# A change to a kernel

A Trainium2 kernel in raw Bass. Each change is traced through the code before it is run; then its result is given, and at the end why.

## The inputs

From the reference program:

~~~python
kernel_name = 'mk_recurrent_d2_jaxref_r8_8f3f67'
~~~

The reference program's inputs, by name, type and shape:

~~~text
L0_attn_w: float32 [4, 512, 128]
L0_attn_Wq: float32 [128, 128]
L0_attn_Wk: float32 [128, 128]
L0_attn_Wv: float32 [128, 128]
L0_attn_Wr: float32 [128, 128]
L0_attn_u_bias: float32 [16, 8]
L0_attn_v_bias: float32 [16, 8]
L0_ffn_w_gate: int32 [384, 128]
L0_ffn_w_up: int32 [384, 128]
L0_ffn_w_down: int32 [128, 384]
L1_attn_Wqkv: float32 [384, 128]
L1_attn_bqkv: float32 [384]
L1_attn_Wproj: float32 [128, 128]
L1_attn_bproj: float32 [128]
L1_ffn_Wr: float32 [128, 8]
L1_ffn_Wi: float32 [8, 128, 128]
L1_ffn_Wo: float32 [8, 128, 128]
~~~

## The kernel

This version passes the check below. Parts that the changes do not touch are left out, as marked.

~~~python
from contextlib import ExitStack
import numpy as np
import concourse.bass as bass
from concourse import mybir
from concourse.alu_op_type import AluOpType as ALU
ACT = mybir.ActivationFunctionType
AX = mybir.AxisListType
F32 = mybir.dt.float32
BF16 = mybir.dt.bfloat16
F16 = mybir.dt.float16
I32 = mybir.dt.int32
P = 128
NB, L, D = 4, 512, 128
H, DH = 16, 8
TPB = L // P
T = NB * TPB
HID = 384
E_CNT, TOPK = 8, 2
SCALE = 1.0 / float(np.sqrt(np.float32(DH)))
DEQ = 1.0 / 127.0
EPS = 1e-5
BIG = 1e30
# ... lines 23 to 28 stand in the diff
WIDE = L + P
WQ, WV, WK, WG, WU, WD, WI, WP, WQKV = 0, 1, 2, 3, 6, 9, 12, 20, 21
WBLOCKS = 24
QKVR = 3 * D + E_CNT
QK_DVE, PV_DVE = 2, 1
MOE_DVE = 4
def tables():
# ... lines 36 to 56 left out
    last = np.zeros((P, T), np.float32)
    last[P - 1, TPB - 1::TPB] = BIG
    small = np.concatenate([np.eye(P, dtype=np.float32), tri, last], 1)
    def halves(a):
        hi = a.astype(np.float16)
        return np.stack([hi, (a - hi.astype(np.float64)).astype(np.float16)], 2)
    return {
        "c_small": small,
# ... lines 65 to 68 left out
def build(nc, w, Wq, Wk, Wv, Wr, u_bias, v_bias, w_gate, w_up, w_down,
          Wqkv, bqkv, Wproj, bproj, Wr1, Wi, Wo, c_small, c_waves, c_rot, c_mask, out):
    ctx = ExitStack()
    with ctx:
        def sb(name, shape, dt=F32):
# ... lines 74 to 83 stand in the diff
        xnT = sb("xnT", [P, NB * L + 1])
        stats = sb("stats", [P, T, 6])
        mean_var = sb("mean_var", [P, T, 2])
        rstd = sb("rstd", [P, T])
        w_nat = sb("w_nat", [P, WBLOCKS, D])
        w_int = sb("w_int", [P, 9, D], I32)
        wT = sb("wT", [P, WBLOCKS * D + E_CNT])
        wo1 = sb("wo1", [P, E_CNT, D])
        wr_nat = sb("wr_nat", [P, 2, D])
        wr_s = sb("wr_s", [P, SPLITS, 2 * D], BF16)
        small = sb("small", [P, P + E_CNT * E_CNT + T])
        ident = small[:, 0:P]
        tri = small[:, P:P + E_CNT * E_CNT]
        last_key = small[:, P + E_CNT * E_CNT:]
        waves = sb("waves", [P, 2, 2, L], F16)
        rot = sb("rot", [P, 2, L])
        mask = sb("mask", [P, TPB, WIDE])
        ub_col = sb("ub_col", [P, 1])
        vb_col = sb("vb_col", [P, 1])
        ub_row = sb("ub_row", [P, D])
        b_row = sb("b_row", [P, QKVR + D])
        arena = sb("arena", [P, 3 * NB * SPLITS * L // 2])
        parts = arena[:, :].bitcast(BF16).rearrange("p (a b s n) -> p a b s n", a=3, b=NB, s=SPLITS)
# ... lines 107 to 113 stand in the diff
        scale_in = sb("scale_in", [P, 1])
        scale_neg = sb("scale_neg", [P, 1])
        ones = sb("ones", [P, P])
        v_next = sb("v_next", [P, T, D])
        neg_s = sb("neg_s", [P, H, T])
        shift = sb("shift", [P, H, T])
        ffn = sb("ffn", [P, T, D])
        o_all = sb("o_all", [P, T, H, DH + 1])
# ... lines 122 to 124 left out
        wr_st = sb("wr_st", [ROWS, H, 2 * D], BF16)
        work = sb("work", [P, 7680])
        def area(at, *shape):
            n = int(np.prod(shape))
            names = "abcd"[:len(shape)]
            return work[:, at:at + n].rearrange(f"p ({' '.join(names)}) -> p {' '.join(names)}",
                                                **dict(zip(names, shape)))
# ... lines 132 to 140 left out
        def B(i):
            return bank[i // 2][:, i % 2, :]
        in_x = [sem(f"in_x{i}") for i in range(2)]
        in_w0, in_wint, in_w1, in_small, in_tab, in_bias, in_b1 = (
            sem(n) for n in ("in_w0", "in_wint", "in_w1", "in_small", "in_tab", "in_bias", "in_b1"))
        block = ctx.enter_context(nc.Block())
        S = {}
# ... lines 148 to 151 left out
        names = ["cast", "g_sum", "norm_in", "norm", "reach_in", "reach", "sigma", "v_split", "hi_done", "dve_self", "sd", "xn_ready", "turned_a", "evac_v", "evac_a", "proj", "part1", "part_done",
                 "scr", "wr_done", "init", "tok", "vt", "qk", "neg", "gu", "th", "hT", "down", "th2", "ffn_ready",
                 "g_done", "g_rot", "g_ready", "scored", "maxed", "shifted", "exped", "merged", "turned", "evaced",
# ... lines 155 to 161 stand in the diff
        ldqv = [sem(f"ldqv{i}") for i in range(2)]
# ... lines 163 to 183 stand in the diff
        e1 = work[:, 256:256 + H * T]
        den = area(512, T, H)
        num = area(768, TPB, NB, D)
        sc = area(2816, TPB, NB, NB * H)
        pr = area(3840, TPB, NB, NB * H)
        smax = area(4864, TPB, NB * H)
        ssum = area(5120, TPB, NB * H)
        gate = area(5376, TPB, NB, E_CNT)
        rank = area(5504, TPB, NB * E_CNT)
        rsum = area(5632, TPB, NB)
        lg = area(5648, TPB, NB, E_CNT)
        gt = area(5776, NB, E_CNT * E_CNT)
        eq = area(6032, NB, E_CNT * E_CNT)
        gated = area(6288, 2, (E_CNT - MOE_DVE) * D)
        offset = sb("offset", [P, T])
# ... lines 199 to 218 left out
        BIASES = QKVR + D
        bias_room = w_int[:, :, :].rearrange("p a n -> p (a n)").bitcast(BF16)
        bias_split = [bias_room[:, k * BIASES:(k + 1) * BIASES] for k in range(SPLITS)]
        bias_rows = bias_room[:, SPLITS * BIASES:(SPLITS + 1) * BIASES]
        ones_rows = bias_room[:, (SPLITS + 1) * BIASES:(SPLITS + 1) * BIASES + P]
        @block.sync
        def _(sp):
            sp.dma_start(x[:, 0:8, :], xr[:, 0:8, :]).then_inc(in_x[0], 16)
            sp.dma_start(w_nat[:, WQ, :], Wq).then_inc(in_w0, 16)
            sp.dma_start(w_nat[:, WV, :], Wv).then_inc(in_w0, 16)
            sp.dma_start(w_nat[:, WK, :], Wk).then_inc(in_w0, 16)
            sp.dma_start(wr_nat[:, 0, :], Wr).then_inc(in_w0, 16)
            sp.dma_start(x[:, 8:16, :], xr[:, 8:16, :]).then_inc(in_x[1], 16)
            sp.dma_start(waves[:, :, :], c_waves).then_inc(in_tab, 16)
            sp.dma_start(rot[:, :, :], c_rot).then_inc(in_tab, 16)
            sp.dma_start(mask[:, :, :], c_mask).then_inc(in_tab, 16)
            sp.dma_start(w_nat[:, WI:WI + E_CNT, :], Wi.rearrange("e d h -> d e h")).then_inc(in_w1, 16)
            sp.dma_start(w_nat[:, WP, :], Wproj).then_inc(in_w1, 16)
            sp.dma_start(w_nat[:, WQKV:WQKV + 3, :], Wqkv.rearrange("(k p) c -> p k c", p=P)).then_inc(in_w1, 16)
# ... lines 238 to 245 stand in the diff
                for r in range(SPLITS):
                    rows = slice(r * SPLITS * DH, (r + 1) * SPLITS * DH)
                    sp.dma_start(qv_st[rows, b % 2, :], piece(qv_parts, h, b, 0, 3)).then_inc(ldqv[b % 2], 16)
            def load_quk(h, b, base):
                if base is not None:
                    sp.wait_ge(S["scored"], base)
                for r in range(SPLITS):
# ... lines 253 to 263 stand in the diff
                    load_quk(0, b - 1, 4 * (b - 2) if b >= 3 else None)
            with sp.Fori(1, H) as h:
                for b in range(NB):
# ... lines 267 to 272 left out
            for i in range(TPB):
                sp.wait_ge(S["fin"], i + 1)
                sp.dma_start(group(outr, i), group(x, i)).then_inc(S["stored"], 16)
            sp.wait_ge(S["stored"], 16 * TPB)
        @block.gpsimd
        def _(pool):
            pool.memset(eps_col[:, :], EPS).then_inc(S["init"], 1)
            pool.memset(b_row[:, 3 * D:QKVR], 0.0).then_inc(S["init"], 1)
            pool.memset(xnT[:, NB * L:], 0.0).then_inc(S["init"], 1)
            pool.memset(ones[:, :], 1.0).then_inc(S["init"], 1)
# ... lines 283 to 305 stand in the diff
                    pool.wait_ge(S["scored"], free)
                cols = slice(half * 256, half * 256 + 256)
                pool.tensor_tensor(g_sum[:, half, :], turned_g[:, half, 0:256], turned_g[:, half, 256:512],
                                   ALU.add).then_inc(S["g_sum"], 1)
                pool.tensor_tensor(g_sb[:, par, 0, cols], turned_g[:, half, 0:256], turned_g[:, half, 256:512],
                                   ALU.add).then_inc(S["g_sum"], 1)
                pool.wait_ge(S["g_sum"], 2 * n + 2)
                pool.tensor_tensor(g_sb[:, par, 1, cols], g_sum[:, half, :], g_sb[:, par, 0, cols],
                                   ALU.subtract).then_inc(S["g_ready"], 1)
            def merge(U, i):
                pool.wait_ge(S["exped"], U + 1)
                cols = slice(i * P, i * P + P)
                pool.tensor_tensor(prob[:, i, cols], prob[:, i, cols], prob[:, i, L:WIDE],
                                   ALU.add).then_inc(S["merged"], 1)
            def head(h, first, last):
                for b in range(NB):
                    for i in range(TPB):
                        ahead = {1: 1, 3: 2}.get(i)
                        if ahead and not (last and b + ahead >= NB):
# ... lines 325 to 348 stand in the diff
            rotate(1, 0, 1, None)
            rotate(2, 1, 0, None)
            head(0, True, False)
# ... lines 352 to 356 left out
            for i in range(TPB):
                if i == 2:
                    pool.wait_ge(S["den"], 1)
                    for j in (2, 3):
                        f = group(ffn, j).rearrange("p n (h d) -> p n h d", h=H)
                        pool.tensor_tensor(f, f, group(den, j).unsqueeze(3).to_broadcast([P, NB, H, DH]), ALU.mult)\
                            .then_inc(S["gate_over"], 1)
                pool.tensor_tensor(num[:, i].rearrange("p n (h d) -> p n h d", h=H),
                                   group(v_next, i).rearrange("p n (h d) -> p n h d", h=H),
                                   group(e1v, i).unsqueeze(3).to_broadcast([P, NB, H, DH]), ALU.mult).then_inc(S["next_share"], 1)
# ... lines 367 to 377 left out
            def expert_sums(i, tiles):
# ... lines 379 to 384 left out
                    pool.tensor_tensor(num[:, i, n, :], tmp[:, 0:D], tmp[:, D:2 * D], ALU.add).then_inc(S["moe_part"], 1)
                if tiles[-1] == NB - 1:
                    pool.wait_ge(S["moe_part"], NB * i + NB)
                    pool.wait_ge(S["moe_own"], NB * i + NB)
                    pool.tensor_tensor(group(moe, i), group(moe, i), num[:, i], ALU.add).then_inc(S["moes"], 1)
# ... lines 390 to 402 left out
            expert_sums(2, second)
            value_products(7, 3)
            expert_sums(3, first)
# ... lines 406 to 451 stand in the diff
                    act.wait_ge(S["pvd"], U - 3)
                act.activation(probT[:, u % 4, 0, :], B(4 + u % 2), ACT.Copy, scale=P_TOP).then_inc(S["hi_done"], 1)
            def head(h, first):
                for b in range(NB):
                    for i in range(TPB):
# ... lines 457 to 463 left out
                        bias = shift[:, h, u:u + 1] if isinstance(h, int) else shift[:, bass.ds(h, 1), u:u + 1]
                        act.activation(prob[:, i, :], s_sb[:, i, :], ACT.Exp, bias=bias,
                                       scale=scale_in[:, 0:1]).then_inc(S["exped"], 1)
# ... lines 467 to 519 left out
            def moe_tanh(i):
                act.wait_ge(S["moes"], i + 1)
                act.activation(th_moe[:, i, :].rearrange("p (n c) -> p n c", n=NB), group(moe, i), ACT.Tanh,
                               scale=0.5).then_inc(S["gth"], 1)
# ... lines 524 to 540 left out
            qkv_out(3)
            first, second = (0, 1), (2, 3)
            gate_experts(0, first)
# ... lines 544 to 558 stand in the diff
        @block.vector
        def _(dve):
            c = [0]
            def link(ins):
# ... lines 563 to 579 stand in the diff
                                          op0=ALU.mult, op1=ALU.max))
# ... lines 581 to 586 stand in the diff
            link(dve.tensor_scalar(scale_neg[:, :], sigma[:, :], -SCALE, None, ALU.mult))
            link(dve.reciprocal(sigma[:, :], sigma[:, :]))
# ... lines 589 to 648 stand in the diff
            link(dve.tensor_scalar(s_next, s_next, scale_neg[:, 0:1], None, ALU.mult))
# ... lines 650 to 667 stand in the diff
                    dve.wait_ge(S["g_ready"], n - 1)
                dve.tensor_tensor(turned_g[:, half, :], B(6), rot[:, half, :], ALU.mult).then_inc(S["g_rot"], 1)
            def o_evacuate(h, b, n):
                dve.wait_ge(S["pvd"], 4 * n + 4)
                dst = o_all[:, 4 * b:4 * b + 4, h, :] if isinstance(h, int) else o_all[:, 4 * b:4 * b + 4, bass.ds(h, 1), :]
                src = B(7)[:, 0:4 * VW].rearrange("p (i s d) -> p i d s", i=4, s=SPLITS)
                if not isinstance(h, int):
                    dst = dst.rearrange("p i a d -> p i (a d)")
                dve.tensor_reduce(dst, src, AX.X, ALU.add).then_inc(S["o_evac"], 1)
            def low_half(U, u):
                dve.wait_ge(S["hi_done"], U + 1)
                dve.scalar_tensor_tensor(out=probT[:, u % 4, 1, :], in0=B(4 + u % 2), scalar=P_TOP, in1=probT[:, u % 4, 0, :],
                                         op0=ALU.mult, op1=ALU.subtract).then_inc(S["evaced"], 1)
# ... lines 681 to 777 left out
                dve.scalar_tensor_tensor(out=o, in0=m, scalar=-1.0, in1=r, op0=ALU.mult, op1=ALU.mult).then_inc(S["offset"], 1)
# ... lines 779 to 892 left out
            experts(3, second)
            result1(2)
# ... lines 895 to 956 stand in the diff
                cols = slice(half * 256, half * 256 + 256)
                wr = wr_st[:, h, :] if isinstance(h, int) else wr_st[:, bass.ds(h, 1), :].rearrange("p a n -> p (a n)")
                pe.matmul(B(6)[:, 0:256], wr[:, 0:D], qv_st[:, par, cols], start=True, stop=True)
                pe.matmul(B(6)[:, 256:512], wr[:, D:2 * D], qv_st[:, par, cols], start=True, stop=True)\
                    .then_inc(S["g_done"], 1)
            def scores(U, par, spar, i, first):
# ... lines 963 to 969 left out
                for n, (pg, pw) in enumerate(((0, 0), (0, 1), (1, 0))):
                    g_low = g_sb[:, spar, pg, i * P:(i + 1) * P]
                    g_up = g_sb[:, spar, pg, i * P + 1:(i + 1) * P + 1]
                    done = n == 2
# ... lines 974 to 978 left out
            def transpose(U, par, i, first):
                pe.wait_ge(S["merged"], U + 1)
                if not first:
                    pe.wait_ge(S["evaced"], U - 1)
                for c in range(TPB):
                    ins = pe.transpose(B(4 + par)[:, c * P:(c + 1) * P], prob[:, i, c * P:(c + 1) * P], ident)
                ins.then_inc(S["turned"], 1)
# ... lines 986 to 1020 left out
            pe.wait_ge(S["ffn_ready"], NB)
            pe.wait_ge(in_tab, 48)
# ... lines 1023 to 1028 stand in the diff
            turn(2, 0, 1, 0, False)
            head(0, True, False)
            with pe.Fori(1, H - 1) as h:
# ... lines 1032 to 1040 left out
            for n in range(2):
                for j in range(4):
                    e = 4 * n + j
                    ins = pe.matmul(B(n)[:, j * D:(j + 1) * D], wT[:, (WI + e) * D:(WI + e + 1) * D], wo1[:, e, :],
# ... lines 1045 to 1144 left out
~~~

## The check

Each version is built for the chip and then run in the instruction-level simulator with its race detector on. The run must end, and the outputs must be finite and agree with the reference within bounds. A version can fail by a data race, a semaphore race, a deadlock, NaN or inf, wrong values, a read of memory that it has not written, or a refusal by the build. The simulator fills memory that was never written with NaN and refuses most reads of bytes that still belong to an earlier tile.

## Change 1, to the kernel above

~~~diff
--- before.py
+++ after.py
@@ -23,6 +23,7 @@
 G_TOP = 2.0 ** 14
 P_TOP = 2.0 ** 12
 SPLITS = 3
+SLOTS = 2 * SPLITS - 1
 VW = SPLITS * (DH + 1)
 ROWS = SPLITS * SPLITS * DH
 T_LAG, LOW_LAG, V_LAG = 4, 5, 6
@@ -74,10 +75,10 @@
             return ctx.enter_context(nc.sbuf_tensor(name, shape, dt))
         def sem(name):
             return ctx.enter_context(nc.semaphore(name))
-        qv_parts = nc.dram_tensor("qv_parts", (H, NB, SPLITS, DH, L), BF16, kind="Internal").ap()
-        qu_parts = nc.dram_tensor("qu_parts", (H, NB, SPLITS, DH, L), BF16, kind="Internal").ap()
-        k_parts = nc.dram_tensor("k_parts", (H, NB, 5, DH, L), BF16, kind="Internal").ap()
-        wr_parts = nc.dram_tensor("wr_parts", (H, 5, DH, 2 * D), BF16, kind="Internal").ap()
+        qv_parts = nc.dram_tensor("qv_parts", (NB, H, DH, SPLITS, L), BF16, kind="Internal").ap()
+        qu_parts = nc.dram_tensor("qu_parts", (NB, H, DH, SPLITS, L), BF16, kind="Internal").ap()
+        k_parts = nc.dram_tensor("k_parts", (NB, H, DH, SLOTS, L), BF16, kind="Internal").ap()
+        wr_parts = nc.dram_tensor("wr_parts", (DH, SLOTS, H, 2 * D), BF16, kind="Internal").ap()
         x = sb("x", [P, T, D])
         eps_col = sb("eps_col", [P, 1])
         xn = sb("xn", [P, T, D])
@@ -107,7 +108,6 @@
         qkv = arena[:, 0:T * QKVR].rearrange("p (t c) -> p t c", t=T)
         rest = sb("rest", [P, 2, L])
         v_parts = sb("v_parts", [P, T, H, VW], BF16)
-        v_now = sb("v_now", [P, 2, D])
         norms = sb("norms", [P, 2])
         reach = sb("reach", [P, 1])
         sigma = sb("sigma", [P, 1])
@@ -155,7 +155,8 @@
                  "pvd", "o_evac", "e1_in", "e1", "x2_ready", "sd2", "xn2", "turned_b", "evac_b", "qkvd", "qkvb",
                  "wcd", "wcb", "moed", "moes", "lmax", "lexp", "pmax", "pexp", "attn", "attnT", "attnTs", "pj",
                  "res", "gth", "fin", "stored", "pool_order", "bias_rows", "next_share", "product_used", "product", "probs",
-                 "den", "gate_over", "gated", "moe_own", "moe_part", "offset", "gate"]
+                 "den", "gate_over", "gated", "moe_own", "moe_part", "offset", "gate", "swap", "wr_split", "part2", "part3", "rest", "x_high", "x_low", "v_out", "v_moved", "aggr",
+                 "turned_w", "evac_w", "w16", "q_u", "hg"]
         for n in names:
             s_(n)
         ld = [sem(f"ld{i}") for i in range(2)]
@@ -163,21 +164,23 @@
         ld_wr = sem("ld_wr")
         xr = w.rearrange("b (i p) c -> p (b i) c", p=P)
         outr = out.rearrange("b (i p) c -> p (b i) c", p=P)
-        fills_a = [(0, "w", 0)] + [(i, "x", i - 1) for i in range(1, 5)] + [(i, "w", i - 4) for i in range(5, 10)]
-        dve_fills = [f for f, _, _ in fills_a if f % 2 == 1]
-        act_fills = [f for f, _, _ in fills_a if f % 2 == 0]
-        def after_a(eng, f):
-            if f % 2:
+        FILLS = 5
+        dve_fills, act_fills = (1, 3), (0, 2, 4)
+        def after_fill(eng, f):
+            if f in dve_fills:
                 eng.wait_ge(S["evac_v"], dve_fills.index(f) + 1)
             else:
                 eng.wait_ge(S["evac_a"], act_fills.index(f) + 1)
         prod0 = area(0, T, D)
-        tq = area(2048, 2, D)
         s_next = work[:, 2304:2560]
         th = area(2560, 3, L)
-        hg = area(4096, 2, L)
-        hTt = area(5120, 3, L)
+        q_u = area(2048, 2, D)
+        hg = [area(4096, L), area(4096 + L, L), rest[:, 0, :]]
+        hidden = [area(5120, 3, L), area(0, 3, L)]
         th2 = area(6656, 2, L)
+        x16 = xn[:, :, :].rearrange("p t c -> p (t c)").bitcast(F16).rearrange("p (s n) -> p s n", s=2)
+        w16 = w_nat[:, WG:WG + 3, :].rearrange("p a c -> p (a c)").bitcast(F16)
+        v_all = o_all[:, :, :, :].rearrange("p t h d -> p (t h d)")[:, 0:T * D].rearrange("p (t c) -> p t c", t=T)
         def group(a, i):
             return a[:, i::TPB]
         e1d = work[:, 0:H * T]
@@ -238,8 +241,8 @@
             sp.dma_start(wT[:, WBLOCKS * D:], Wr1).then_inc(in_w1, 16)
             sp.dma_start(wo1[:, :, :], Wo.rearrange("e h d -> h e d")).then_inc(in_w1, 16)
             def piece(scr, h, b, lo, hi):
-                at = scr[h:h + 1, b] if isinstance(h, int) else scr[bass.ds(h, 1), b]
-                return at[:, lo:hi].rearrange("a s d n -> (a s d) n")
+                at = scr[b, h:h + 1] if isinstance(h, int) else scr[b, bass.ds(h, 1)]
+                return at[:, :, lo:hi].rearrange("a d s n -> (a d) s n")
             def load_qv(h, b, base):
                 if base is not None:
                     sp.wait_ge(S["g_done"], base)
@@ -253,11 +256,26 @@
                     rows = slice(r * SPLITS * DH, (r + 1) * SPLITS * DH)
                     sp.dma_start(qu_st[rows, b % 2, :], piece(qu_parts, h, b, 0, 3)).then_inc(ld[b % 2], 16)
                     sp.dma_start(k_st[rows, b % 2, :], piece(k_parts, h, b, r, r + 3)).then_inc(ld[b % 2], 16)
-            sp.wait_ge(S["wr_done"], 16 * 5)
+            sp.wait_ge(S["wr_split"], 1)
+            for s in range(SLOTS):
+                sp.dma_start(wr_parts[:, s].rearrange("d h n -> h d n"), wr_s[:, s % 3, :]).then_inc(S["wr_done"], 16)
+            for b in range(NB):
+                for kind, scr in enumerate((qv_parts, qu_parts, k_parts)):
+                    sp.wait_ge(S["part3"], 3 * b + kind + 1)
+                    sp.dma_start(scr[b].rearrange("h d s n -> (h d) s n")[:, 0:SPLITS],
+                                 parts[:, kind, b]).then_inc(S["scr"], 16)
+                sp.dma_start(k_parts[b].rearrange("h d s n -> (h d) s n")[:, SPLITS:],
+                             parts[:, 2, b, 0:SPLITS - 1]).then_inc(S["scr"], 16)
+            sp.wait_ge(S["wr_done"], 16 * SLOTS)
             for r in range(SPLITS):
                 rows = slice(r * SPLITS * DH, (r + 1) * SPLITS * DH)
-                sp.dma_start(wr_st[rows, :, :], wr_parts[:, r:r + 3].rearrange("h s d n -> (s d) h n")).then_inc(ld_wr, 16)
-            sp.wait_ge(S["scr"], 16 * NB * 11)
+                sp.dma_start(wr_st[rows, :, :].rearrange("a h n -> a (h n)"),
+                             wr_parts[:, r:r + 3].rearrange("d s h n -> d s (h n)")).then_inc(ld_wr, 16)
+            sp.wait_ge(S["v_out"], T)
+            sp.dma_start(v_next[0:P - 1, :, :], v_all[1:P, :, :]).then_inc(S["v_moved"], 16)
+            sp.dma_start(v_next[P - 1:P, 0:T - 1, :], v_all[0:1, 1:T, :]).then_inc(S["v_moved"], 16)
+            sp.dma_start(v_next[P - 1:P, T - 1, :], v_all[0:1, 0, :]).then_inc(S["v_moved"], 16)
+            sp.wait_ge(S["scr"], 16 * NB * 4)
             for b in range(NB):
                 load_qv(0, b, 2 * (b - 1) if b >= 2 else None)
                 if b >= 1:
@@ -283,23 +301,59 @@
             pool.memset(v_parts[:, :, :, DH:DH + 1], 1.0).then_inc(S["init"], 1)
             pool.memset(v_parts[:, :, :, 2 * DH + 1:2 * DH + 2], 0.0).then_inc(S["init"], 1)
             pool.memset(v_parts[:, :, :, 3 * DH + 2:], 0.0).then_inc(S["init"], 1)
-            pool.dma_start(small[:, :], c_small).then_inc(in_small, 16)
-            pool.dma_start(w_int[:, 0:3, :], w_gate.rearrange("(k p) c -> p k c", p=P)).then_inc(in_wint, 16)
-            pool.dma_start(w_int[:, 3:6, :], w_up.rearrange("(k p) c -> p k c", p=P)).then_inc(in_wint, 16)
-            pool.dma_start(w_int[:, 6:9, :], w_down.rearrange("d (k h) -> d k h", k=3)).then_inc(in_wint, 16)
-            pool.dma_start(ub_col[:, :], u_bias.rearrange("h (d o) -> (h d) o", o=1)).then_inc(in_bias, 16)
-            pool.dma_start(vb_col[:, :], v_bias.rearrange("h (d o) -> (h d) o", o=1)).then_inc(in_bias, 16)
-            pool.dma_start(ub_row[:, :], u_bias.rearrange("h d -> (h d)").partition_broadcast(P)).then_inc(in_bias, 16)
             pool.dma_start(b_row[:, 0:3 * D], bqkv.partition_broadcast(P)).then_inc(in_b1, 16)
             pool.dma_start(b_row[:, QKVR:], bproj.partition_broadcast(P)).then_inc(in_b1, 16)
-            pool.wait_ge(S["part_done"], 1)
-            for s in range(5):
-                pool.dma_start(wr_parts[:, s], wr_s[:, s % 3, :]).then_inc(S["wr_done"], 16)
+            order = [0]
+            def done(ins):
+                order[0] += 1
+                ins.then_inc(S["pool_order"], 1)
+                pool.wait_ge(S["pool_order"], order[0])
+            pool.wait_ge(in_w0, 64)
+            pair = wr_nat[:, 0, :].rearrange("p (k two) -> p k two", two=2)
+            swap = wr_nat[:, 1, :].rearrange("p (k two) -> p k two", two=2)
+            pool.wait_ge(S["norm_in"], 2)
+            pool.tensor_copy(swap[:, :, 0], pair[:, :, 1]).then_inc(S["swap"], 1)
+            pool.tensor_copy(swap[:, :, 1], pair[:, :, 0]).then_inc(S["swap"], 1)
+            pool.wait_ge(S["swap"], 2)
+            both = wr_nat[:, :, :].rearrange("p a c -> p (a c)")
+            done(pool.tensor_copy(wr_s[:, 0, :], both))
+            done(pool.tensor_tensor(both, both, wr_s[:, 0, :], ALU.subtract))
+            done(pool.tensor_copy(wr_s[:, 1, :], both))
+            pool.tensor_tensor(wr_s[:, 2, :], both, wr_s[:, 1, :], ALU.subtract).then_inc(S["wr_split"], 1)
+            pool.wait_ge(in_wint, 48)
+            for k in range(3):
+                pool.tensor_copy(w_nat[:, WG + 3 * k:WG + 3 * k + 3, :], w_int[:, 3 * k:3 * k + 3, :]).then_inc(S["cast"], 1)
+            pool.wait_ge(in_b1, 32)
+            pool.wait_ge(S["init"], 7)
+            pool.wait_ge(S["cast"], 3)
+            zero = ones_rows
+            done(pool.memset(bias_rows, 0.0))
+            done(pool.memset(zero, 0.0))
+            for k in range(SPLITS):
+                zeros = zero[:, 0:1].to_broadcast([P, BIASES])
+                done(pool.tensor_tensor(bias_split[k], b_row[:, :], zeros, ALU.add))
+                if k < SPLITS - 1:
+                    done(pool.tensor_tensor(b_row[:, :], b_row[:, :], bias_split[k], ALU.subtract))
+                row = slice(32 * k, 32 * k + 1)
+                done(pool.tensor_tensor(bias_rows[row, :], bias_split[k][row, :], zeros[row, :], ALU.add))
+            pool.memset(ones_rows, 1.0).then_inc(S["bias_rows"], 1)
             for b in range(NB):
-                for kind, (scr, n) in enumerate(((qv_parts, 3), (qu_parts, 3), (k_parts, 5))):
-                    pool.wait_ge(S["part_done"], 2 + 3 * b + kind)
-                    for s in range(n):
-                        pool.dma_start(scr[:, b, s], parts[:, kind, b, s % 3, :]).then_inc(S["scr"], 16)
+                cols = slice(b * L, (b + 1) * L)
+                pool.wait_ge(S["x_high"], b + 1)
+                pool.tensor_tensor(x16[:, 1, cols], xnT[:, cols], x16[:, 0, cols], ALU.subtract).then_inc(S["x_low"], 1)
+            for n in range(3 * NB):
+                pool.wait_ge(S["part2"], n + 1)
+                pool.tensor_tensor(parts[:, n % 3, n // 3, 2, :], rest[:, n % 2, :], parts[:, n % 3, n // 3, 1, :],
+                                   ALU.subtract).then_inc(S["part3"], 1)
+            pool.wait_ge(S["v_moved"], 48)
+            for b in range(NB):
+                ts = slice(TPB * b, TPB * b + TPB)
+                vn = v_all[:, ts, :].rearrange("p t (h d) -> p t h d", h=H)
+                v1, v2, v3 = (v_parts[:, ts, :, (DH + 1) * k:(DH + 1) * k + DH] for k in range(3))
+                done(pool.tensor_copy(v1, vn))
+                done(pool.tensor_tensor(vn, vn, v1, ALU.subtract))
+                done(pool.tensor_copy(v2, vn))
+                pool.tensor_tensor(v3, vn, v2, ALU.subtract).then_inc(S["v_split"], 1)
             def rotate(n, par, half, free):
                 pool.wait_ge(S["g_rot"], n + 1)
                 if free is not None:
@@ -325,24 +379,6 @@
                             free = None if first and b + ahead < 2 else h * 16 + 4 * (b + ahead - 1)
                             rotate(h * 8 + 2 * (b + ahead) + (i == 1), (b + ahead) % 2, int(i == 1), free)
                         merge(h * 16 + 4 * b + i, i)
-            order = [0]
-            def done(ins):
-                order[0] += 1
-                ins.then_inc(S["pool_order"], 1)
-                pool.wait_ge(S["pool_order"], order[0])
-            pool.wait_ge(in_b1, 32)
-            pool.wait_ge(S["cast"], 3)
-            zero = ones_rows
-            done(pool.memset(bias_rows, 0.0))
-            done(pool.memset(zero, 0.0))
-            for k in range(SPLITS):
-                zeros = zero[:, 0:1].to_broadcast([P, BIASES])
-                done(pool.tensor_tensor(bias_split[k], b_row[:, :], zeros, ALU.add))
-                if k < SPLITS - 1:
-                    done(pool.tensor_tensor(b_row[:, :], b_row[:, :], bias_split[k], ALU.subtract))
-                row = slice(32 * k, 32 * k + 1)
-                done(pool.tensor_tensor(bias_rows[row, :], bias_split[k][row, :], zeros[row, :], ALU.add))
-            pool.memset(ones_rows, 1.0).then_inc(S["bias_rows"], 1)
             pool.wait_ge(S["ffn_ready"], NB)
             pool.memset(g_sb[:, :, :, L:], 0.0).then_inc(S["init"], 1)
             rotate(0, 0, 0, None)
@@ -406,46 +442,72 @@
             expert_sums(3, second)
         @block.scalar
         def _(act):
+            act.dma_start(small[:, :], c_small).then_inc(in_small, 16)
+            act.dma_start(vb_col[:, :], v_bias.rearrange("h (d o) -> (h d) o", o=1)).then_inc(in_bias, 16)
+            act.dma_start(ub_col[:, :], u_bias.rearrange("h (d o) -> (h d) o", o=1)).then_inc(in_bias, 16)
+            act.dma_start(ub_row[:, :], u_bias.rearrange("h d -> (h d)").partition_broadcast(P)).then_inc(in_bias, 16)
+            act.dma_start(w_int[:, 0:3, :], w_gate.rearrange("(k p) c -> p k c", p=P)).then_inc(in_wint, 16)
+            act.dma_start(w_int[:, 3:6, :], w_up.rearrange("(k p) c -> p k c", p=P)).then_inc(in_wint, 16)
+            act.dma_start(w_int[:, 6:9, :], w_down.rearrange("d (k h) -> d k h", k=3)).then_inc(in_wint, 16)
             act.wait_ge(S["init"], 7)
             act.wait_ge(S["norm_in"], 2)
             act.activation(norms[:, :], norms[:, :], ACT.Sqrt).then_inc(S["norm"], 1)
-            act.wait_ge(S["dve_self"], 2 * T)
+            act.wait_ge(S["aggr"], T)
             act.activation(rstd[:, :], mean_var[:, :, 1], ACT.Sqrt, bias=eps_col[:, 0:1]).then_inc(S["sd"], 1)
-            for f, what, n in fills_a:
-                if f % 2 == 0:
-                    act.wait_ge(S["turned_a"], f + 1)
-                    dst = wT[:, n * 512:(n + 1) * 512] if what == "w" else xnT[:, n * 512:(n + 1) * 512]
-                    act.activation(dst, B(f % 8), ACT.Copy).then_inc(S["evac_a"], 1)
-            act.wait_ge(in_w0, 64)
-            act.wait_ge(S["cast"], 5)
-            act.activation(wr_s[:, 0, :], wr_nat[:, :, :], ACT.Copy).then_inc(S["part1"], 1)
+            for f in act_fills:
+                act.wait_ge(S["turned_a"], f + 1)
+                dst = wT[:, 0:L] if f == 0 else xnT[:, (f - 1) * L:f * L]
+                act.activation(dst, B(f), ACT.Copy).then_inc(S["evac_a"], 1)
+            for b in range(NB):
+                cols = slice(b * L, (b + 1) * L)
+                after_fill(act, b + 1)
+                act.wait_ge(S["turned_a"], FILLS)
+                act.activation(x16[:, 0, cols], xnT[:, cols], ACT.Copy).then_inc(S["x_high"], 1)
+            def part1(n):
+                b, kind = n // 3, n % 3
+                act.wait_ge(S["proj"], 2 * b + (1 if kind < 2 else 2))
+                src = B(2 * b + (kind == 2))
+                if kind < 2:
+                    act.activation(parts[:, kind, b, 0, :], src, ACT.Identity,
+                                   bias=(vb_col, ub_col)[kind][:, 0:1]).then_inc(S["part1"], 1)
+                else:
+                    act.activation(parts[:, kind, b, 0, :], src, ACT.Copy).then_inc(S["part1"], 1)
+            def part2(n):
+                act.wait_ge(S["rest"], n + 1)
+                act.activation(parts[:, n % 3, n // 3, 1, :], rest[:, n % 2, :], ACT.Copy).then_inc(S["part2"], 1)
             act.wait_ge(S["sigma"], 1)
-            for b in range(NB):
-                for kind in range(3):
-                    act.wait_ge(S["proj"], 2 * b + (1 if kind < 2 else 2))
-                    src = B(2 * b + (kind == 2))
-                    if kind < 2:
-                        act.activation(parts[:, kind, b, 0, :], src, ACT.Identity,
-                                       bias=(vb_col, ub_col)[kind][:, 0:1]).then_inc(S["part1"], 1)
-                    else:
-                        act.activation(parts[:, kind, b, 0, :], src, ACT.Copy).then_inc(S["part1"], 1)
+            part1(0)
+            for n in range(1, 3 * NB):
+                part1(n)
+                part2(n - 1)
+            part2(3 * NB - 1)
+            for k in range(2):
+                act.wait_ge(S["turned_w"], k + 1)
+                act.activation(wT[:, (k + 1) * L:(k + 2) * L], B(k), ACT.Copy).then_inc(S["evac_w"], 1)
+            act.wait_ge(S["evac_w"], 2)
+            act.activation(w16, wT[:, WG * D:(WG + 6) * D], ACT.Copy).then_inc(S["w16"], 1)
             for t in range(T):
                 act.wait_ge(S["tok"], t + 1)
-                if t >= 2:
-                    act.wait_ge(S["v_split"], t - 1)
-                act.activation(v_now[:, t % 2, :], B(t % 8)[:, 128:256], ACT.Copy).then_inc(S["vt"], 1)
-                act.activation(v_next[:, t, :], B(t % 8)[:, 256:384], ACT.Copy).then_inc(S["vt"], 1)
-            for b in range(NB):
-                for k in range(3):
-                    j = 3 * b + k
-                    act.wait_ge(S["gu"], j + 1)
-                    if j >= 3:
-                        act.wait_ge(S["hT"], j - 2)
-                    act.activation(th[:, j % 3, :], B(2 * k), ACT.Tanh, scale=DEQ / 2).then_inc(S["th"], 1)
+                act.wait_ge(S["neg"], t + 1)
+                act.activation(v_all[:, t, :], B(2 + t % 6)[:, D:2 * D], ACT.Copy).then_inc(S["v_out"], 1)
+            for k in range(2, 5):
+                act.wait_ge(S["turned_w"], k + 1)
+                act.activation(wT[:, (k + 1) * L:(k + 2) * L], B(6 + k % 2), ACT.Copy).then_inc(S["evac_w"], 1)
+            def gate_tanh(j):
+                act.wait_ge(S["gu"], j + 1)
+                if j >= 3:
+                    act.wait_ge(S["hT"], j - 2)
+                act.activation(th[:, j % 3, :], B(2 * (j % 3)), ACT.Tanh, scale=DEQ / 2).then_inc(S["th"], 1)
+            def out_tanh(b):
                 act.wait_ge(S["down"], b + 1)
                 if b >= 2:
                     act.wait_ge(S["ffn_ready"], b - 1)
                 act.activation(th2[:, b % 2, :], B(6 + b % 2), ACT.Tanh, scale=DEQ ** 3 / 4).then_inc(S["th2"], 1)
+            for j in range(3 * NB):
+                gate_tanh(j)
+                if j >= 5 and j % 3 == 2:
+                    out_tanh(j // 3 - 1)
+            out_tanh(NB - 1)
             def high_half(U, u, first):
                 act.wait_ge(S["turned"], U + 1)
                 if not first:
@@ -544,15 +606,15 @@
             score_exp(1)
             gate_experts(0, second)
             for i in range(2, TPB):
-                moe_tanh(i - 2)
                 router_exp(i)
                 attnT_out(i - 2)
                 gate_experts(i - 1, first)
+                moe_tanh(i - 2)
                 score_exp(i)
                 gate_experts(i - 1, second)
-            moe_tanh(2)
             attnT_out(2)
             gate_experts(3, first)
+            moe_tanh(2)
             gate_experts(3, second)
             moe_tanh(3)
             attnT_out(3)
@@ -563,17 +625,23 @@
                 c[0] += 1
                 ins.then_inc(S["qk"], 1)
                 dve.wait_ge(S["qk"], c[0])
-            dve.wait_ge(in_w0, 64)
-            for k, src in enumerate((w_nat[:, WQ, :], wr_nat[:, 0, :])):
-                dve.tensor_tensor_reduce(rest[:, k, 0:D], src, src, 1.0, 0.0, ALU.mult, ALU.add, norms[:, k:k + 1])\
-                    .then_inc(S["norm_in"], 1)
-            for half in range(2):
-                dve.wait_ge(in_x[half], 16)
-                for t in range(8 * half, 8 * half + 8):
-                    dve.bn_stats(stats[:, t, :], x[:, t, :]).then_inc(S["dve_self"], 1)
+            dve.wait_ge(in_x[0], 16)
             for t in range(T):
-                dve.wait_ge(S["dve_self"], T)
-                dve.bn_aggr(mean_var[:, t, :], stats[:, t, :]).then_inc(S["dve_self"], 1)
+                if t == 8:
+                    dve.wait_ge(in_w0, 64)
+                    for k, src in enumerate((w_nat[:, WQ, :], wr_nat[:, 0, :])):
+                        dve.tensor_tensor_reduce(rest[:, k, 0:D], src, src, 1.0, 0.0, ALU.mult, ALU.add,
+                                                 norms[:, k:k + 1]).then_inc(S["norm_in"], 1)
+                    dve.wait_ge(in_x[1], 16)
+                dve.bn_stats(stats[:, t, :], x[:, t, :]).then_inc(S["dve_self"], 1)
+            for t in range(T):
+                dve.wait_ge(S["dve_self"], t + 1)
+                dve.bn_aggr(mean_var[:, t, :], stats[:, t, :]).then_inc(S["aggr"], 1)
+            dve.wait_ge(S["sd"], 1)
+            link(dve.reciprocal(rstd[:, :], rstd[:, :]))
+            for t in range(T):
+                dve.tensor_scalar(xn[:, t, :], x[:, t, :], mean_var[:, t, 0:1], rstd[:, t:t + 1],
+                                  ALU.subtract, ALU.mult).then_inc(S["xn_ready"], 1)
             dve.wait_ge(in_bias, 48)
             dve.wait_ge(S["norm"], 1)
             link(dve.scalar_tensor_tensor(out=reach[:, :], in0=vb_col[:, :], scalar=-1.0, in1=vb_col[:, :],
@@ -581,6 +649,10 @@
             link(dve.scalar_tensor_tensor(out=reach[:, :], in0=norms[:, 0:1], scalar=float(np.sqrt(D)), in1=reach[:, :],
                                           op0=ALU.mult, op1=ALU.add))
             dve.tensor_tensor(reach[:, :], reach[:, :], norms[:, 1:2], ALU.mult).then_inc(S["reach_in"], 1)
+            def fill_out(f):
+                dve.wait_ge(S["turned_a"], f + 1)
+                dve.tensor_copy(xnT[:, (f - 1) * L:f * L], B(f)).then_inc(S["evac_v"], 1)
+            fill_out(dve_fills[0])
             dve.wait_ge(S["reach"], 1)
             link(dve.tensor_scalar(sigma[:, :], B(7)[:, 0:1], 4.0, 1.0 / G_TOP, ALU.max, ALU.mult))
             link(dve.tensor_scalar(scale_in[:, :], sigma[:, :], SCALE, None, ALU.mult))
@@ -589,60 +661,28 @@
             link(dve.tensor_scalar(ub_row[:, :], ub_row[:, :], sigma[:, 0:1], None, ALU.mult))
             link(dve.tensor_tensor(ub_col[:, :], ub_col[:, :], sigma[:, :], ALU.mult))
             link(dve.tensor_tensor(vb_col[:, :], vb_col[:, :], sigma[:, :], ALU.mult))
-            dve.wait_ge(in_wint, 48)
-            for k in range(3):
-                dve.tensor_copy(w_nat[:, WG + 3 * k:WG + 3 * k + 3, :], w_int[:, 3 * k:3 * k + 3, :]).then_inc(S["cast"], 1)
-            dve.wait_ge(in_w0, 64)
-            pair = wr_nat[:, 0, :].rearrange("p (k two) -> p k two", two=2)
-            swap = wr_nat[:, 1, :].rearrange("p (k two) -> p k two", two=2)
-            dve.tensor_copy(swap[:, :, 0], pair[:, :, 1]).then_inc(S["cast"], 1)
-            dve.tensor_copy(swap[:, :, 1], pair[:, :, 0]).then_inc(S["cast"], 1)
-            dve.wait_ge(S["sd"], 1)
-            dve.reciprocal(rstd[:, :], rstd[:, :]).then_inc(S["dve_self"], 1)
-            dve.wait_ge(S["dve_self"], 2 * T + 1)
-            for t in range(T):
-                dve.tensor_scalar(xn[:, t, :], x[:, t, :], mean_var[:, t, 0:1], rstd[:, t:t + 1],
-                                  ALU.subtract, ALU.mult).then_inc(S["xn_ready"], 1)
-            for f, what, n in fills_a:
-                if f % 2 == 1:
-                    dve.wait_ge(S["turned_a"], f + 1)
-                    dst = wT[:, n * 512:(n + 1) * 512] if what == "w" else xnT[:, n * 512:(n + 1) * 512]
-                    dve.tensor_copy(dst, B(f % 8)).then_inc(S["evac_v"], 1)
             dve.wait_ge(S["evac_a"], 1)
             link(dve.tensor_scalar(wT[:, WQ * D:(WQ + 1) * D], wT[:, WQ * D:(WQ + 1) * D], sigma[:, 0:1], None, ALU.mult))
             dve.sem_inc(S["sigma"], 1)
-            dve.wait_ge(S["part1"], 1)
-            r = rest[:, 0, 0:2 * D]
-            link(dve.tensor_tensor(r, wr_nat[:, :, :].rearrange("p a c -> p (a c)"), wr_s[:, 0, :], ALU.subtract))
-            link(dve.tensor_copy(wr_s[:, 1, :], r))
-            dve.tensor_tensor(wr_s[:, 2, :], r, wr_s[:, 1, :], ALU.subtract).then_inc(S["part_done"], 1)
-            dve.wait_ge(in_bias, 48)
-            for b in range(NB):
-                for kind in range(3):
-                    n = 1 + 3 * b + kind
-                    dve.wait_ge(S["part1"], n + 2 if kind == 0 else n + 1)
-                    r = rest[:, n % 2, :]
-                    src = B(2 * b + (kind == 2))
-                    s1, s2, s3 = (parts[:, kind, b, s, :] for s in range(3))
-                    if n >= 2:
-                        dve.wait_ge(S["part_done"], n - 1)
-                    if kind < 2:
-                        link(dve.scalar_tensor_tensor(out=r, in0=src, scalar=(vb_col, ub_col)[kind][:, 0:1], in1=s1,
-                                                      op0=ALU.add, op1=ALU.subtract))
-                    else:
-                        link(dve.tensor_tensor(r, src, s1, ALU.subtract))
-                    link(dve.tensor_copy(s2, r))
-                    dve.tensor_tensor(s3, r, s2, ALU.subtract).then_inc(S["part_done"], 1)
+            fill_out(dve_fills[1])
+            for n in range(3 * NB):
+                b, kind = n // 3, n % 3
+                dve.wait_ge(S["part1"], min(n + 2 if kind == 0 else n + 1, 3 * NB))
+                if n >= 2:
+                    dve.wait_ge(S["part3"], n - 1)
+                src = B(2 * b + (kind == 2))
+                if kind < 2:
+                    ins = dve.scalar_tensor_tensor(out=rest[:, n % 2, :], in0=src, scalar=(vb_col, ub_col)[kind][:, 0:1],
+                                                   in1=parts[:, kind, b, 0, :], op0=ALU.add, op1=ALU.subtract)
+                else:
+                    ins = dve.tensor_tensor(rest[:, n % 2, :], src, parts[:, kind, b, 0, :], ALU.subtract)
+                ins.then_inc(S["rest"], 1)
             for t in range(T):
-                dve.wait_ge(S["vt"], 2 * t + 2)
-                link(dve.tensor_tensor(tq[:, t % 2, :], B(t % 8)[:, 0:128], ub_row[:, :], ALU.add))
-                dve.tensor_tensor(prod0[:, t, :], B(t % 8)[:, 384:512], tq[:, t % 2, :], ALU.mult).then_inc(S["neg"], 1)
-                vn = v_now[:, t % 2, :].rearrange("p (h d) -> p h d", h=H)
-                v1, v2, v3 = (v_parts[:, t, :, (DH + 1) * k:(DH + 1) * k + DH] for k in range(3))
-                link(dve.tensor_copy(v1, vn))
-                link(dve.tensor_tensor(vn, vn, v1, ALU.subtract))
-                link(dve.tensor_copy(v2, vn))
-                dve.tensor_tensor(v3, vn, v2, ALU.subtract).then_inc(S["v_split"], 1)
+                dve.wait_ge(S["tok"], t + 1)
+                bank_t = B(2 + t % 6)
+                dve.tensor_copy(q_u[:, t % 2, :], bank_t[:, 0:D]).then_inc(S["q_u"], 1)
+                dve.wait_ge(S["q_u"], t + 1)
+                dve.tensor_tensor(prod0[:, t, :], bank_t[:, 2 * D:3 * D], q_u[:, t % 2, :], ALU.mult).then_inc(S["neg"], 1)
             dve.wait_ge(S["neg"], T)
             link(dve.tensor_reduce(s_next, prod0.rearrange("p t (h d) -> p (t h) d", d=DH), AX.X, ALU.add))
             dve.wait_ge(in_small, 16)
@@ -650,18 +690,31 @@
             link(dve.tensor_tensor(neg_s[:, :, :].rearrange("p h t -> p t h"),
                                    s_next.rearrange("p (t h) -> p t h", h=H),
                                    last_key.unsqueeze(2).to_broadcast([P, T, H]), ALU.add))
-            for b in range(NB):
-                for k in range(3):
-                    j = 3 * b + k
-                    dve.wait_ge(S["th"], j + 1)
-                    link(dve.scalar_tensor_tensor(out=hg[:, j % 2, :], in0=th[:, j % 3, :], scalar=1.0, in1=B(2 * k),
-                                                  op0=ALU.add, op1=ALU.mult))
-                    if b >= 1:
-                        dve.wait_ge(S["down"], b)
-                    dve.tensor_tensor(hTt[:, k, :], B(2 * k + 1), hg[:, j % 2, :], ALU.mult).then_inc(S["hT"], 1)
+            def hidden_gate(j):
+                if j >= 3:
+                    dve.wait_ge(S["hT"], j - 2)
+                dve.wait_ge(S["th"], j + 1)
+                dve.scalar_tensor_tensor(out=hg[j % 3], in0=th[:, j % 3, :], scalar=1.0, in1=B(2 * (j % 3)),
+                                         op0=ALU.add, op1=ALU.mult).then_inc(S["hg"], 1)
+            def hidden_up(j):
+                b = j // 3
+                if b >= 2:
+                    dve.wait_ge(S["down"], b - 1)
+                dve.wait_ge(S["hg"], j + 1)
+                dve.tensor_tensor(hidden[b % 2][:, j % 3, :], B(2 * (j % 3) + 1), hg[j % 3], ALU.mult).then_inc(S["hT"], 1)
+            def ffn_out(b):
                 dve.wait_ge(S["th2"], b + 1)
                 dve.scalar_tensor_tensor(out=ffn[:, 4 * b:4 * b + 4, :].rearrange("p t c -> p (t c)"), in0=th2[:, b % 2, :],
                                          scalar=1.0, in1=B(6 + b % 2), op0=ALU.add, op1=ALU.mult).then_inc(S["ffn_ready"], 1)
+            hidden_gate(0)
+            for j in range(3 * NB):
+                if j + 1 < 3 * NB:
+                    hidden_gate(j + 1)
+                hidden_up(j)
+                if j >= 5 and j % 3 == 2:
+                    ffn_out(j // 3 - 1)
+            ffn_out(NB - 1)
+            dve.wait_ge(S["v_split"], NB)
             def rotate(n, half, first):
                 dve.wait_ge(S["g_done"], n + 1)
                 if not first:
@@ -895,62 +948,82 @@
             result1(3)
         @block.tensor
         def _(pe):
-            pe.wait_ge(S["reach_in"], 1)
-            pe.wait_ge(S["init"], 7)
-            pe.matmul(B(7)[:, 0:1], ones[:, :], reach[:, :], start=True, stop=True).then_inc(S["reach"], 1)
             pe.wait_ge(in_small, 16)
-            for f, what, n in fills_a:
-                if f == 7:
-                    pe.wait_ge(S["sd"], 1)
-                    pe.wait_ge(S["xn_ready"], 1)
-                if f >= 8:
-                    after_a(pe, f - 8)
-                if what == "w":
-                    if n == 0:
-                        pe.wait_ge(in_w0, 64)
-                        pe.wait_ge(S["cast"], 3)
-                    if n == 3:
-                        pe.wait_ge(in_w1, 80)
-                else:
-                    pe.wait_ge(S["xn_ready"], 4 * n + 4)
+            pe.wait_ge(in_w0, 64)
+            pe.wait_ge(S["cast"], 1)
+            for f in range(FILLS):
+                if f:
+                    pe.wait_ge(S["xn_ready"], 4 * f)
                 for j in range(4):
-                    src = w_nat[:, 4 * n + j, :] if what == "w" else xn[:, 4 * n + j, :]
-                    ins = pe.transpose(B(f % 8)[:, j * P:(j + 1) * P], src, ident)
+                    src = xn[:, 4 * (f - 1) + j, :] if f else w_nat[:, j, :]
+                    ins = pe.transpose(B(f)[:, j * P:(j + 1) * P], src, ident)
                 ins.then_inc(S["turned_a"], 1)
-            for f in range(10):
-                after_a(pe, f)
+                if f == 1:
+                    pe.wait_ge(S["reach_in"], 1)
+                    pe.wait_ge(S["init"], 7)
+                    pe.matmul(B(7)[:, 0:1], ones[:, :], reach[:, :], start=True, stop=True).then_inc(S["reach"], 1)
             pe.wait_ge(S["sigma"], 1)
             for b in range(NB):
                 for blk, bk in ((WQ, 0), (WK, 1)):
-                    pe.matmul(B(2 * b + bk), wT[:, blk * D:(blk + 1) * D], xnT[:, b * L:(b + 1) * L],
+                    f = 2 * b + bk
+                    if f < FILLS:
+                        after_fill(pe, f)
+                    after_fill(pe, b + 1)
+                    pe.matmul(B(f), wT[:, blk * D:(blk + 1) * D], xnT[:, b * L:(b + 1) * L],
                               start=True, stop=True).then_inc(S["proj"], 1)
+            def turn_weights(k, b8):
+                for j in range(4):
+                    ins = pe.transpose(b8[:, j * P:(j + 1) * P], w_nat[:, 4 * (k + 1) + j, :], ident)
+                ins.then_inc(S["turned_w"], 1)
+            pe.wait_ge(S["cast"], 3)
+            for k in range(2):
+                pe.wait_ge(S["rest"], 2 + k)
+                turn_weights(k, B(k))
             for t in range(T):
-                b8 = B(t % 8)
-                if t < 8:
-                    pe.wait_ge(S["part_done"], 1 + 3 * (t // 2) + (2 if t % 2 == 0 else 3))
+                b8 = B(2 + t % 6)
+                if t < 6:
+                    pe.wait_ge(S["rest"], (5, 6, 8, 9, 11, 12)[t])
                 else:
-                    pe.wait_ge(S["vt"], 2 * (t - 7))
-                    pe.wait_ge(S["neg"], t - 7)
-                pe.matmul(b8[:, 0:256], xnT[:, t * P:(t + 1) * P], wT[:, 0:256], start=True, stop=True)
-                pe.matmul(b8[:, 256:512], xnT[:, t * P + 1:(t + 1) * P + 1], wT[:, 128:384],
+                    pe.wait_ge(S["v_out"], t - 5)
+                pe.matmul(b8[:, 0:D], ones[0:1, :], ub_row[0:1, :], start=True, stop=False)
+                pe.matmul(b8[:, 0:D], xnT[:, t * P:(t + 1) * P], wT[:, WQ * D:(WQ + 1) * D], start=False, stop=True)
+                pe.matmul(b8[:, D:2 * D], xnT[:, t * P:(t + 1) * P], wT[:, WV * D:(WV + 1) * D], start=True, stop=True)
+                pe.matmul(b8[:, 2 * D:3 * D], xnT[:, t * P + 1:(t + 1) * P + 1], wT[:, WK * D:(WK + 1) * D],
                           start=True, stop=True).then_inc(S["tok"], 1)
-            pe.wait_ge(S["vt"], 2 * T)
-            pe.wait_ge(S["neg"], T)
-            for b in range(NB):
-                for k in range(3):
-                    if b >= 1:
-                        pe.wait_ge(S["hT"], 3 * (b - 1) + k + 1)
-                    pe.matmul(B(2 * k), wT[:, (WG + k) * D:(WG + k + 1) * D], xnT[:, b * L:(b + 1) * L], start=True, stop=True)
-                    pe.matmul(B(2 * k + 1), wT[:, (WU + k) * D:(WU + k + 1) * D], xnT[:, b * L:(b + 1) * L],
-                              start=True, stop=True).then_inc(S["gu"], 1)
+            pe.wait_ge(in_w1, 80)
+            for k in range(2, 5):
+                if k == 4:
+                    pe.wait_ge(S["evac_w"], 3)
+                else:
+                    pe.wait_ge(S["v_out"], 10 + k + 1)
+                turn_weights(k, B(6 + k % 2))
+            def gate_up(j):
+                b, k = j // 3, j % 3
+                if j >= 3:
+                    pe.wait_ge(S["hT"], j - 2)
+                for which, blk in ((0, k), (1, 3 + k)):
+                    for part in range(2):
+                        ins = pe.matmul(B(2 * k + which), w16[:, blk * D:(blk + 1) * D], x16[:, part, b * L:(b + 1) * L],
+                                        start=(part == 0), stop=(part == 1))
+                ins.then_inc(S["gu"], 1)
+            def down(b):
                 pe.wait_ge(S["hT"], 3 * b + 3)
                 if b >= 2:
                     pe.wait_ge(S["ffn_ready"], b - 1)
                 for i in range(TPB):
                     for k in range(3):
-                        ins = pe.matmul(B(6 + b % 2)[:, i * P:(i + 1) * P], hTt[:, k, i * P:(i + 1) * P],
+                        ins = pe.matmul(B(6 + b % 2)[:, i * P:(i + 1) * P], hidden[b % 2][:, k, i * P:(i + 1) * P],
                                         wT[:, (WD + k) * D:(WD + k + 1) * D], start=(k == 0), stop=(k == 2))
                 ins.then_inc(S["down"], 1)
+            pe.wait_ge(S["w16"], 1)
+            pe.wait_ge(S["x_low"], NB)
+            pe.wait_ge(S["v_out"], T)
+            pe.wait_ge(S["evac_w"], 5)
+            for j in range(3 * NB):
+                gate_up(j)
+                if j >= 4 and j % 3 == 1:
+                    down(j // 3 - 1)
+            down(NB - 1)
             def turn(n, h, par, half, first):
                 if not first:
                     pe.wait_ge(S["g_rot"], n)
@@ -1023,6 +1096,7 @@
             pe.wait_ge(ld_wr, 48)
             pe.wait_ge(ldqv[0], 48)
             pe.wait_ge(S["init"], 8)
+            pe.wait_ge(S["v_split"], NB)
             turn(0, 0, 0, 0, True)
             turn(1, 0, 0, 1, False)
             pe.wait_ge(ldqv[1], 48)
~~~

### Trace

1. The hunks, in order.
- `SLOTS = 5`; the DRAM scratch is relaid to `(NB, H, DH, s, L)` and `(DH, SLOTS, H, 2 * D)`. `v_now` goes.
- Semaphores are added. `hg` becomes three buffers, the third being `rest[:, 0, :]`. `hidden[1]` lies on `area(0, 3, L)`, `x16` on `xn`, `w16` on `w_nat` blocks 3 to 5, `v_all` on `o_all`.
- SP takes over the scratch stores and builds `v_next` by DMA.
- Pool takes over swap, casts, wr split, bias rows (moved earlier), `x_low`, `part3` and the v split.
- ACT takes some loads, `part2`, fills, `w16`, `v_out`, and a new tanh order; `moe_tanh` moves later.
- DVE gets a new norm order, `rest`, `prod0` and a pipelined FFN.
- PE gets five fills, `turn_weights`, new `tok` banks, fp16 gate/up, and waits on `v_split`.

2. Scratch layout. A store writes `[128, 3, 512]` into `(h d) s n`, with one extra k store into slots 3 and 4 from splits 0 and 1. That makes four DMAs per b, and `16 * NB * 4` = 256 matches. A load takes `[8, 3, 512]` into 24 rows, so the row is 3d+s. `wr_st` takes `d s (h n)`, also 3d+s. Slots r to r+2 pair every split with every other over r = 0..2. `wr_done` is 16*5 = 80, which matches.

3. Start-up: is there a cycle? PE fill 0 needs `cast` 1. Pool reaches the casts after `in_w0`, `norm_in` 2 (DVE at t == 8) and `in_wint` (ACT's DMAs, issued first). ACT needs `aggr` 16 for `sd`, and DVE reaches that without Pool. DVE then writes `xn`, signals `reach_in`, and waits for `turned_a` 2. PE needs `xn_ready` 4 for that and then runs the reach matmul. `sigma` needs `evac_a` 1, which needs fill 0. The chain closes without a cycle. Init is seven memsets before these waits, and the eighth is `g_sb`.

4. `x16` on `xn`: ACT's `act.wait_ge(S["turned_a"], FILLS)` puts every transpose read of `xn` first. 2048 fp32 hold 2 x 2048 fp16. `w16` holds 768 fp16 in 384 fp32; blocks 3 to 5 were read by fill 0 and `turn_weights(0)`, and `evac_w` 2 stands before the write. Closed.

5. Projection parts, n = 0: DVE waits `part1` >= 2, ACT has issued `part1(0)` and `part1(1)`, and then `part2(0)` waits `rest` 1. n = 3: DVE wants `part1` 5; ACT reaches `part1(4)` after `part2(2)`, which needs `rest` 3. n = 9 wants 11, n = 11 wants 12. No cycle. The kind-0 wait keeps ACT and DVE off one bank at once. Reuse of `rest[n % 2]` is held by `dve.wait_ge(S["part3"], n - 1)`, which covers Pool's read of n-2.

6. Banks. `turn_weights(0)` on B(0) waits `rest` 2 and B(1) waits 3; both banks are read by then. `tok` t = 0..5 uses banks 2..7 with rest 5, 6, 8, 9, 11, 12; the last readers are n = 4, 5, 7, 8, 10, 11, so these agree. t = 6 waits `v_out` 1 and t = 15 waits 10. ACT reads the bank only after `neg` t+1, so DVE and ACT do not meet. k = 2 on B(6) waits `v_out` 13 (last use t = 10); k = 3 waits 14 (t = 11); k = 4 waits `evac_w` 3. In a `tok` bank the q group of two matmuls ends before the next `start=True`, so the bank-wide bit clear that the Trainium skill's PSUM page describes harms nothing.

7. `v_all`: 2048 of the 2304 floats of `o_all`. The `v_next` DMAs wait `v_out` 16, the in-place split waits `v_moved` 48, and DVE and PE wait `v_split` 4 before the heads. Row 127 of tile T-1 gets a finite stand-in, and `last_key` adds BIG there. Closed.

8. FFN buffers. `th` and `hg` reuse waits `hT` j-2. `hidden[1]` lies on `prod0`, which only DVE touches, earlier in its own stream, and DVE waits on `qk` after the `tensor_reduce` that reads it. `hidden[b % 2]` waits `down` b-1. In ACT's order for j = 5: `out_tanh(1-1)` needs `down` 1, which PE issues at j = 4 after `gate_up(4)`, with `hT` 3. Fine.

9. Is `hg[2]`, which is `rest[:, 0, :]`, free when `hidden_gate(2)` writes it? Its last tenants are n = 10: DVE writes it, ACT's `part2(10)` reads it, and Pool's `pool.tensor_tensor(parts[:, n % 3, n // 3, 2, :], rest[:, n % 2, :], ...)` reads it and brings `part3` to 11. DVE's last wait on `part3` is at n = 11: `n - 1` = 10, meaning Pool's n = 9. So DVE's own stream does not cover Pool's n = 10.

10. Could another chain cover it? Before `hidden_gate(2)` DVE waits on `tok`, `q_u`, `neg`, `in_small`, `qk`, `hg`, `hT` and `th`.
- `th` 3 is ACT's, behind `gu` 3.
- `gu` is PE's, behind `w16`, `x_low` 4, `v_out` 16 and `evac_w` 5.
- `w16` and `v_out` are ACT's, after `part2`; ACT's read is therefore ordered, and Pool's is not.
- `x_low` is Pool's, but its loop stands before the `part3` loop.
- `evac_w` and `tok` rest on `rest`, `neg` and `v_out`.

`part3` 11 and 12 are waited on only by SP, whose later signals are `scr` and `v_moved`. `v_moved` returns to Pool, and `v_split` reaches DVE only at `dve.wait_ge(S["v_split"], NB)`, after all of the FFN. No chain runs from Pool's read of n = 10 to the write of `hg[2]`. The Trainium skill's overview says the engines run in parallel and are ordered only by semaphores, so this write-after-read stands unordered. On a likely schedule the sixteen `tok` tiles separate the two in time, but nothing forces that.

11. Remaining places. Pool operands are all SBUF. The w_int reuse by `bias_room` waits `cast` 3. The later `moe_tanh` position depends on `gate_experts` and PE lines left out, so it is not judged.

12. Weighing: layout, banks, counts and start-up close. The single fault is `hg[2]` in `rest[:, 0, :]` against Pool's `part3` read of n = 10, a missing order on every schedule, which a race detector that follows semaphores should report at `hidden_gate(2)`. The main doubt is whether the detector reports accesses far apart in time. The forecast is a data race in SBUF.

Verdict before the run: it fails with a data race (chance of passing: 24 in 100).

### Result

The version failed with a data race.

~~~text
RaceCondition: Single-core race (core 0)
WRITE(rest) without proper synchronization with prior op READ(rest) which is Pool instruction #49, but this WRITE is only synchronized with Pool instructions through #48.
Prior Instruction I-379 :  PL TensorTensor wait:S[part2]>=11 out=[dt.bfloat16@arena_set+11776:[[18432, 128], [1, 512]]] in=[dt.float32@rest_set:[[1024, 128], [1, 512]], dt.bfloat16@arena_set+11264:[[18432, 128], [1, 512]]] op=AluOpType.subtract  update:S[part3]++1
Current Instruction I-1768 : DVE TensorScalarPtr wait:S[th]>=3 out=[dt.float32@rest_set:[[1024, 128], [1, 512]]] in=[dt.float32@work_set+3584:[[7680, 128], [1, 512]], 1, dt.float32@bank2_set:[[1024, 128], [1, 512]]] op0=AluOpType.add reverse0=False op1=AluOpType.mult reverse1=False apply_transpose=False is_tensor_scalar_addr=False is_scalar_tensor_tensor=True is_tensor_tensor_scan=False negate_second_output=False  update:S[hg]++1
~~~

## Trying a fix

Step 9 of the trace found this fault. The late WRITE(rest) is `hidden_gate(2)` with th >= 3; the prior READ(rest) is Pool's subtraction for n = 10 behind part2 >= 11. DVE is synchronized through Pool #48, the read is #49. A direct `part3` wait before that write supplies the order.

~~~diff
--- before.py
+++ after.py
@@ -707,4 +707,5 @@
                 dve.scalar_tensor_tensor(out=ffn[:, 4 * b:4 * b + 4, :].rearrange("p t c -> p (t c)"), in0=th2[:, b % 2, :],
                                          scalar=1.0, in1=B(6 + b % 2), op0=ALU.add, op1=ALU.mult).then_inc(S["ffn_ready"], 1)
+            dve.wait_ge(S["part3"], 3 * NB)
             hidden_gate(0)
             for j in range(3 * NB):
~~~

`part3` reaches 12 in Pool's loop, which needs `part2` and nothing of the FFN, so the wait closes no cycle; all of DVE's `rest` signals come earlier. It puts both halves of `rest` behind Pool's reads, and therefore `hg[2]` is free. The other printed buffer and bank reuses appear ordered. The risk is a second fault hidden so far, above all in the heads or the moved `moe_tanh` calls, whose partners are partly left out. Chance of passing: 74 in 100.

The patched version passed the check.

The run confirms that with the added wait the check passes; the patched version was not run on a chip. The patch cures the fault. It orders slightly more than needed: `part3` 11 before `hidden_gate(2)` would do, but `3 * NB` also waits for n = 11, whose row no gate buffer uses, and holds back gates 0 and 1. It gives up that possible overlap with Pool and keeps all of the change.

## Why change 1 failed

The deciding rule, from the Trainium skill's overview, is that engines run in parallel and only semaphores order them. Before the change DVE itself did every printed access to `rest`, and `hg` lay apart in `area(4096, 2, L)`, so no reader on another engine had to be waited for. A chip could overwrite the row early and spoil the third split of a query part; the long `tok` phase makes that unlikely in time, and it is not run.

The trace in hindsight. Steps 9 and 10 decided it, and they hold in their conclusion. Step 12's doubt, whether the detector "reports accesses far apart in time", is settled for this pair, which the detector reported.

Step 5's counts, "n = 9 wants 11, n = 11 wants 12", hold: `min(n + 2 if kind == 0 else n + 1, 3 * NB)` gives 11 and 12. Step 10 is false in one detail: it lists `hT` among DVE's waits before `hidden_gate(2)`, but `hidden_gate` waits on `hT` only for `j >= 3`, and `hidden_gate(3)` comes later in DVE's stream. Its conclusion does not rest on that entry. It is also false that SP's later signals are only `scr` and `v_moved`: SP's loads after those stores raise `ld_wr`, `ldqv` and `ld` too. In the printed code PE waits on `ld_wr` and `ldqv` only after the FFN, so they bring no order to `hidden_gate(2)` either. Step 11 left the later `moe_tanh` order unjudged because its partners are left out; the patched version passed with that order kept.

To carry over. When a new buffer is laid on an old scratch row, list every engine that read or wrote the row's last contents and find a wait, direct or through other engines, that covers the last trip that used that row; here the loop's own reuse wait of `n - 1` leaves the last two trips uncovered.
